# A change to a kernel

A Trainium2 kernel in Tile for eight cores. Each change is traced through the code before it is run; then its result is given, and at the end why.

## The inputs

From the reference program:

~~~python
kernel_name = 'mk_conv_seq_d1_conv_nchw512_3e84c6'
def setup_float32(seed: int = 0):
    np.random.seed(seed)
    _w = jnp.asarray
    def _rec_inputs():
        import jax
        import jax.numpy as jnp
        _gk = jax.random.key(0)
        x = -0.0001732 + 1 * jax.random.normal(jax.random.fold_in(_gk, 1), (4, 512, 48, 48), jnp.float32)
        return x
    x = _rec_inputs()
    def _L0_conv_setup():
        import math
        import jax, jax.numpy as jnp
        import numpy as np
        EPS = 1e-05
        NUM_GROUPS = 32
        def _group_norm(x, scale, bias):
            b, c, h, w = x.shape
            xr = x.reshape(b, NUM_GROUPS, c // NUM_GROUPS, h, w)
            mean = xr.mean(axis=(2, 3, 4), keepdims=True)
            var = xr.var(axis=(2, 3, 4), keepdims=True)
            xn = ((xr - mean) * jax.lax.rsqrt(var + EPS)).reshape(b, c, h, w)
            return xn * scale[None, :, None, None] + bias[None, :, None, None]
        key = jax.random.key(0)
        ks = jax.random.split(key, 4)
        B, C, H, W = (4, 512, 48, 48)
        return {'x': jax.random.normal(ks[0], (B, C, H, W), dtype=jnp.float32), 'gn_scale': jnp.ones((C,), dtype=jnp.float32), 'gn_bias': jnp.zeros((C,), dtype=jnp.float32), 'qkv_w': jax.random.normal(ks[1], (3 * C, C), dtype=jnp.float32) * (1.0 / math.sqrt(C)), 'qkv_b': jnp.zeros((3 * C,), dtype=jnp.float32), 'proj_w': jax.random.normal(ks[2], (C, C), dtype=jnp.float32) * (1.0 / math.sqrt(C)), 'proj_b': jnp.zeros((C,), dtype=jnp.float32), 'num_heads': 8}
    _L0_conv_all = _L0_conv_setup()
    _L0_conv_in = {k: v for k, v in _L0_conv_all.items() if k in ('gn_scale', 'gn_bias', 'qkv_w', 'qkv_b', 'proj_w', 'proj_b', )}
    del _L0_conv_all
    return {
        "x": x,
        "L0_conv_gn_scale": _L0_conv_in["gn_scale"],
        "L0_conv_gn_bias": _L0_conv_in["gn_bias"],
        "L0_conv_qkv_w": _L0_conv_in["qkv_w"],
        "L0_conv_qkv_b": _L0_conv_in["qkv_b"],
        "L0_conv_proj_w": _L0_conv_in["proj_w"],
        "L0_conv_proj_b": _L0_conv_in["proj_b"],
    }
def setup_inputs():
    return {k: jnp.asarray(v).astype(jnp.bfloat16) for k, v in setup_float32(0).items()}
~~~

## The kernel

This version passes the check below. Lines that stand in the diff are not repeated here, as marked.

~~~python
import numpy as np
from concourse import mybir
import concourse.bass as bass
from concourse.libnrt import PhysicalAddress, get_dma_mask_from_physical, logical_to_physical_core_id
from concourse.masks import make_identity
BF = mybir.dt.bfloat16
F16 = mybir.dt.float16
F32 = mybir.dt.float32
I32 = mybir.dt.int32
ACT = mybir.ActivationFunctionType
ALU = mybir.AluOpType
ET = mybir.EngineType
# ... lines 13 to 19 stand in the diff
GROUP = [list(range(8))]
def input_shard_spec():
    return {"x": (("core_a", "core_b"), None, "hbm", None)}
def _phys(arm, rank):
    lg = arm.logical - arm.logical % 8 + rank
    return logical_to_physical_core_id(lg, arm.node_id_4 & 1, trn_type="TRN2")
def _route(arm, rank, engines=16):
    me, to = arm.pa.phys, _phys(arm, rank)
    free = get_dma_mask_from_physical(me, to)
    mine = [e for e in range(16) if free >> e & 1][:engines]
    pa = PhysicalAddress.from_phys(to)
    return dict(pid=pa.pnc, routing_id=pa.rid, dma_engine_mask=sum(1 << e for e in mine)), len(mine)
def kernel(tc, ins, outs):
    nc = tc.nc
    x_in = ins["x"][0].rearrange("(ct p) h w -> p ct (h w)", p=128)
    gsc, gbi = ins["L0_conv_gn_scale"], ins["L0_conv_gn_bias"]
    qkv_w, qkv_b = ins["L0_conv_qkv_w"], ins["L0_conv_qkv_b"]
    proj_w, proj_b = ins["L0_conv_proj_w"], ins["L0_conv_proj_b"]
    out = outs[0]
    import contextlib
    with contextlib.ExitStack() as es:
# ... lines 41 to 52 stand in the diff
        pT = cst.tile([128, 4, 512], BF, name="pT")
# ... lines 54 to 75 stand in the diff
        pw_view = proj_w.rearrange("(o p) c -> p o c", p=128)
# ... lines 77 to 93 stand in the diff
        nc.gpsimd.affine_select(out=Gv, in_=Gv, compare_op=ALU.is_ge, fill=0.0, base=0,
                                pattern=[[-16, 8], [0, 16]], channel_multiplier=1)
        nc.gpsimd.affine_select(out=Gv, in_=Gv, compare_op=ALU.is_ge, fill=0.0, base=15,
                                pattern=[[16, 8], [0, 16]], channel_multiplier=-1)
# ... lines 98 to 120 stand in the diff
                assert n == 16
# ... lines 122 to 349 stand in the diff
~~~

## The check

Each version is built for the chip and then run in the instruction-level simulator with its race detector on. The run must end, and the outputs must be finite and agree with the reference within bounds. A version can fail by a data race, a semaphore race, a deadlock, NaN or inf, wrong values, a read of memory that it has not written, or a refusal by the build. The simulator fills memory that was never written with NaN and refuses most reads of bytes that still belong to an earlier tile. Tile gives a tile its slot at its first write; tiles of one tag take their slots in the order in which the code first writes them, while other ready work may be reordered; a deadlock over slots is found when the kernel is built.

## Change 1, to the kernel above

~~~diff
--- before.py
+++ after.py
@@ -13,7 +13,7 @@
 AX = mybir.AxisListType
 T = 1152
 NT = T // 128
-W = 384
+CHUNKS = [(0, 256), (256, 256), (512, 256), (768, 256), (1024, 128)]
 VW = 65
 KV = T + NT * 2 * VW
 SCALE = float(np.float16(1.0 / np.sqrt(np.sqrt(64.0)))) ** 2
@@ -41,12 +41,12 @@
         P = lambda name, bufs: es.enter_context(tc.sbuf_pool(name=name, bufs=bufs))
         cst = P("cst", 1)
         wpool = P("wnat", 2)
-        ppool = P("pexp", 5)
+        ppool = P("pexp", 9)
         npool = P("norm", 2)
-        apool = P("aT", 2)
-        S_ps = es.enter_context(tc.psum_pool(name="S", bufs=2))
+        spool = P("small", 1)
+        apool = P("aT", 3)
+        S_ps = es.enter_context(tc.psum_pool(name="S", bufs=3))
         A_ps = es.enter_context(tc.psum_pool(name="A", bufs=1))
-        M_ps = es.enter_context(tc.psum_pool(name="M", bufs=2))
         x_sb = cst.tile([128, 4, T], BF, name="x_sb")
         xn = cst.tile([128, 4, T], BF, name="xn")
         wT = [cst.tile([128, 4, 384], BF, name=f"wT{h}") for h in range(4)]
@@ -54,22 +54,18 @@
         q_sb = [cst.tile([128, T], F16, name=f"q{h}") for h in range(4)]
         kv_own = [cst.tile([128, KV], F16, name=f"kvo{h}") for h in range(4)]
         kv_par = [cst.tile([128, KV], F16, name=f"kvp{h}") for h in range(4)]
-        y_sb = [cst.tile([128, 4, W], BF, name=f"y{c}") for c in range(3)]
-        recv = [cst.tile([128, 7, 4 * W], BF, name=f"recv{c}") for c in range(3)]
+        y_sb = [cst.tile([128, 4, w], BF, name=f"y{c}") for c, (_, w) in enumerate(CHUNKS)]
+        recv = [cst.tile([128, 7, 4 * w], BF, name=f"recv{c}") for c, (_, w) in enumerate(CHUNKS)]
         stat = cst.tile([128, 8], F32, name="stat")
         stat_par = cst.tile([128, 8], F32, name="stat_par")
         ident = cst.tile([128, 128], BF, name="ident")
         G = cst.tile([128, 128], F32, name="G")
         vecs = cst.tile([128, 32], F32, name="vecs")
         vb = cst.tile([128, 512], BF, name="vb")
-        bq = cst.tile([128, 8], BF, name="bq")
-        bqf = cst.tile([128, 8], F32, name="bqf")
-        pb = cst.tile([128, 4], BF, name="pb")
-        pbf = cst.tile([128, 4], F32, name="pbf")
-        gsb = cst.tile([128, 8], BF, name="gsb")
-        gsf = cst.tile([128, 8], F32, name="gsf")
+        rows = cst.tile([20, 128], BF, name="rows")
+        colf = cst.tile([128, 20], F32, name="colf")
         cc = es.enter_context(tc.collective(
-            replica_groups=GROUP, sems=8,
+            replica_groups=GROUP, sems=10,
             shared_outs=[stat_par[:]] + [t[:] for t in kv_par] + [t[:] for t in recv]))
         sems = cc.sems
         w_view = qkv_w.rearrange("(s h p) c -> p h s c", s=3, h=4, p=128)
@@ -77,17 +73,22 @@
         for ct in range(4):
             nc.sync.dma_start(out=x_sb[:, ct, :], in_=x_in[:, ct, :])
         wn = [None] * 4
-        def load_w(h, eng):
+        def load_w(h):
             wn[h] = wpool.tile([128, 3, 512], BF, name=f"wn{h}", tag="wn")
-            eng.dma_start(out=wn[h][:], in_=w_view[:, h])
-        load_w(0, nc.scalar)
-        with nc.allow_non_contiguous_dma(reason="small vectors"):
-            nc.scalar.dma_start(out=gsb[:, 0:4], in_=gsc.rearrange("(c p) -> p c", p=128))
-            nc.scalar.dma_start(out=gsb[:, 4:8], in_=gbi.rearrange("(c p) -> p c", p=128))
-            nc.scalar.dma_start(out=bq[:], in_=qkv_b[0:1024].rearrange("(c p) -> p c", p=128))
-            nc.scalar.dma_start(out=pb[:], in_=proj_b.rearrange("(c p) -> p c", p=128))
-            nc.scalar.dma_start(out=vb[:], in_=qkv_b[1024:1536].rearrange("(o c) -> o c", o=1).broadcast_to([128, 512]))
-        load_w(1, nc.sync)
+            nc.sync.dma_start(out=wn[h][:], in_=w_view[:, h])
+        load_w(0)
+        nc.sync.dma_start(out=rows[0:4, :], in_=gsc.rearrange("(c p) -> c p", p=128))
+        nc.sync.dma_start(out=rows[4:8, :], in_=gbi.rearrange("(c p) -> c p", p=128))
+        nc.sync.dma_start(out=rows[8:16, :], in_=qkv_b[0:1024].rearrange("(c p) -> c p", p=128))
+        nc.sync.dma_start(out=rows[16:20, :], in_=proj_b.rearrange("(c p) -> c p", p=128))
+        nc.sync.dma_start(out=vb[:], in_=qkv_b[1024:1536].rearrange("(o c) -> o c", o=1).broadcast_to([128, 512]))
+        load_w(1)
+        pwn = wpool.tile([128, 4, 512], BF, name="pwn", tag="pwn", bufs=1)
+        nc.sync.dma_start(out=pwn[:], in_=pw_view)
+        one = spool.tile([128, 1], F32, name="one")
+        nc.vector.memset(one[:], 1.0)
+        warm = spool.tile([128, 1], F32, name="warm")
+        nc.scalar.activation(out=warm[:], in_=one[:], func=ACT.Sqrt)
         make_identity(nc, ident[:])
         nc.gpsimd.memset(G[:], 1.0 / 32.0)
         Gv = G[:].rearrange("p (g c) -> p g c", c=16)
@@ -98,23 +99,22 @@
         for h in range(4):
             ones = kv_own[h][:, T:].rearrange("p (j d) -> p j d", d=VW)[:, :, 64:65]
             nc.gpsimd.memset(ones, 1.0)
-        bn = npool.tile([128, 3, 3, 6], F32, name="bn")
-        mv = npool.tile([128, 4, 2], F32, name="mv")
-        junk = npool.tile([128, T], BF, name="junk")
-        for ct in (0, 1, 2):
+        bn = spool.tile([128, 4, 3, 6], F32, name="bn")
+        mv = spool.tile([128, 4, 2], F32, name="mv")
+        junk = spool.tile([128, T], BF, name="junk")
+        acc = spool.tile([128, 2], F32, name="acc")
+        sq = spool.tile([128, 4], F32, name="sq")
+        st = stat[:].rearrange("p (c k) -> p c k", k=2)
+        nc.scalar.activation(out=junk[:], in_=x_sb[:, 1, :], func=ACT.Identity, accum_out=acc[:, 0:1])
+        nc.scalar.activation(out=junk[:], in_=x_sb[:, 1, :], func=ACT.Square, accum_out=acc[:, 1:2])
+        for ct in (0, 2, 3):
             for c in range(3):
                 nc.vector.bn_stats(out=bn[:, ct, c, :], in_=x_sb[:, ct, c * 384:(c + 1) * 384])
             nc.vector.bn_aggr(out=mv[:, ct, :], in_=bn[:, ct])
-        acc = npool.tile([128, 2], F32, name="acc")
-        nc.scalar.activation(out=junk[:], in_=x_sb[:, 3, :], func=ACT.Identity, accum_out=acc[:, 0:1])
-        junk2 = npool.tile([128, T], BF, name="junk2")
-        nc.scalar.activation(out=junk2[:], in_=x_sb[:, 3, :], func=ACT.Square, accum_out=acc[:, 1:2])
-        st = stat[:].rearrange("p (c k) -> p c k", k=2)
-        nc.vector.tensor_copy(st[:, 0:3, 0], mv[:, 0:3, 0])
-        sq = npool.tile([128, 4], F32, name="sq")
-        nc.vector.tensor_tensor(out=sq[:, 0:3], in0=mv[:, 0:3, 0], in1=mv[:, 0:3, 0], op=ALU.mult)
-        nc.vector.tensor_tensor(out=st[:, 0:3, 1], in0=sq[:, 0:3], in1=mv[:, 0:3, 1], op=ALU.add)
-        nc.vector.tensor_scalar(out=st[:, 3, :], in0=acc[:], scalar1=1.0 / T, scalar2=None, op0=ALU.mult)
+            nc.vector.scalar_tensor_tensor(out=st[:, ct, 1:2], in0=mv[:, ct, 0:1], scalar=mv[:, ct, 0:1],
+                                           in1=mv[:, ct, 1:2], op0=ALU.mult, op1=ALU.add)
+            nc.gpsimd.tensor_copy(st[:, ct, 0:1], mv[:, ct, 0:1])
+        nc.gpsimd.tensor_scalar(out=st[:, 1, :], in0=acc[:], scalar1=1.0 / T, scalar2=0.0, op0=ALU.mult, op1=ALU.add)
         def send_pair(dst, src, sem):
             for arm in tc.SwitchCoreId([ET.Pool], n=128):
                 r, n = _route(arm, arm.logical % 8 ^ 1)
@@ -122,228 +122,269 @@
                 cc.remote_dma(dst, src, remote_sem=sem, **r)
             cc.wait_inc(sem, 16, acquire=[dst])
         send_pair(stat_par[:], stat[:], sems[0])
-        nc.vector.tensor_copy(gsf[:], gsb[:])
-        nc.vector.tensor_copy(bqf[:], bq[:])
-        nc.vector.tensor_copy(pbf[:], pb[:])
+        def slot(dt=F32, n=512):
+            return S_ps.tile([128, 2, n], dt, name="S", tag="S")
         with tc.manual_schedule(engines={ET.PE, ET.Activation}):
-            def w_transpose(h, s, eng="v"):
-                ps = M_ps.tile([128, 1024], BF, name="wt_ps", tag="m")
+            def w_transpose(h, engs):
+                ps = slot(BF, 1024)
+                psf = ps[:].rearrange("p a b -> p (a b)")
+                for s in range(3):
+                    for ct in range(4):
+                        o = (s * 4 + ct) * 128
+                        nc.tensor.transpose(psf[:, o:o + 128], wn[h][:, s, ct * 128:(ct + 1) * 128], ident[:])
+                for s in range(3):
+                    o = wT[h][:, :, s * 128:(s + 1) * 128]
+                    i = psf[:, s * 512:(s + 1) * 512].rearrange("p (c o) -> p c o", c=4)
+                    if engs[s] == "v":
+                        nc.vector.tensor_copy(o, i)
+                    else:
+                        nc.scalar.copy(o, i)
+            def p_transpose():
+                ps = slot(BF, 1024)
+                psf = ps[:].rearrange("p a b -> p (a b)")
                 for ct in range(4):
-                    nc.tensor.transpose(ps[:, ct * 128:(ct + 1) * 128],
-                                        wn[h][:, s, ct * 128:(ct + 1) * 128], ident[:])
-                o = wT[h][:, :, s * 128:(s + 1) * 128]
-                i = ps[:, 0:512].rearrange("p (c o) -> p c o", c=4)
-                if eng == "v":
-                    nc.vector.tensor_copy(o, i)
-                else:
-                    nc.scalar.copy(o, i)
-            for s in range(3):
-                w_transpose(0, s, "s" if s == 1 else "v")
-            gps = M_ps.tile([128, 512], F32, name="gps", tag="m")
+                    for o in range(4):
+                        nc.tensor.transpose(psf[:, (ct * 4 + o) * 128:(ct * 4 + o + 1) * 128],
+                                            pwn[:, o, ct * 128:(ct + 1) * 128], ident[:])
+                for a in range(2):
+                    nc.vector.tensor_copy(pT[:, 2 * a:2 * a + 2, :].rearrange("p c o -> p (c o)"), ps[:, a, :])
+            cps = slot(BF, 1024)
+            nc.tensor.transpose(cps[:, 0, 0:20], rows[:], ident[0:20, 0:20])
+            nc.scalar.copy(colf[:], cps[:, 0, 0:20])
+            gam, bet, bqk, pbf = colf[:, 0:4], colf[:, 4:8], colf[:, 8:16], colf[:, 16:20]
+            w_transpose(0, "sss")
+            gps = A_ps.tile([128, 512], F32, name="av0")
             nc.tensor.matmul(gps[:, 0:8], lhsT=G[:], rhs=stat[:], start=True, stop=False)
             nc.tensor.matmul(gps[:, 0:8], lhsT=G[:], rhs=stat_par[:], start=False, stop=True)
-            gm = npool.tile([128, 4, 2], F32, name="gm")
+            w_transpose(1, "sss")
+            sm4 = lambda name: spool.tile([128, 4], F32, name=name)
+            gm = spool.tile([128, 4, 2], F32, name="gm")
             nc.vector.tensor_copy(gm[:], gps[:, 0:8].rearrange("p (c k) -> p c k", k=2))
-            msq = npool.tile([128, 4], F32, name="msq")
+            msq, var, sd, rs, ga, mg, nb, gb = map(sm4, ["msq", "var", "sd", "rs", "ga", "mg", "nb", "gb"])
             nc.vector.tensor_tensor(out=msq[:], in0=gm[:, :, 0], in1=gm[:, :, 0], op=ALU.mult)
-            var = npool.tile([128, 4], F32, name="var")
             nc.vector.tensor_tensor(out=var[:], in0=gm[:, :, 1], in1=msq[:], op=ALU.subtract)
             nc.vector.tensor_scalar(out=var[:], in0=var[:], scalar1=0.0, scalar2=1e-5, op0=ALU.max, op1=ALU.add)
-            sd = npool.tile([128, 4], F32, name="sd")
             nc.scalar.activation(out=sd[:], in_=var[:], func=ACT.Sqrt)
-            dummy = npool.tile([128, 4], F32, name="dummy")
-            nc.scalar.activation(out=dummy[:], in_=sd[:], func=ACT.Exp, scale=-1.0)
-            rs = npool.tile([128, 4], F32, name="rs")
+            nc.scalar.activation(out=warm[:], in_=sd[:, 0:1], func=ACT.Exp, scale=-1.0)
+            nc.vector.tensor_tensor(out=mg[:], in0=gm[:, :, 0], in1=gam, op=ALU.mult)
             nc.vector.reciprocal(out=rs[:], in_=sd[:])
-            ga = npool.tile([128, 4], F32, name="ga")
-            nc.vector.tensor_tensor(out=ga[:], in0=rs[:], in1=gsf[:, 0:4], op=ALU.mult)
-            mg = npool.tile([128, 4], F32, name="mg")
-            nc.vector.tensor_tensor(out=mg[:], in0=gm[:, :, 0], in1=ga[:], op=ALU.mult)
-            gb = npool.tile([128, 4], F32, name="gb")
-            nc.vector.tensor_tensor(out=gb[:], in0=gsf[:, 4:8], in1=mg[:], op=ALU.subtract)
-            for c in range(3):
+            nc.vector.tensor_tensor(out=ga[:], in0=rs[:], in1=gam, op=ALU.mult)
+            nc.vector.tensor_tensor(out=nb[:], in0=rs[:], in1=mg[:], op=ALU.mult)
+            nc.vector.tensor_tensor(out=gb[:], in0=bet, in1=nb[:], op=ALU.subtract)
+            def normalize(ct, lo, n):
+                nc.vector.tensor_scalar(out=xn[:, ct, lo:lo + n], in0=x_sb[:, ct, lo:lo + n], scalar1=ga[:, ct:ct + 1],
+                                        scalar2=gb[:, ct:ct + 1], op0=ALU.mult, op1=ALU.add)
+            for lo, n in ((0, 256), (256, 384), (640, 512)):
                 for ct in range(4):
-                    s = slice(c * 384, (c + 1) * 384)
-                    nc.vector.tensor_scalar(out=xn[:, ct, s], in0=x_sb[:, ct, s], scalar1=ga[:, ct:ct + 1],
-                                            scalar2=gb[:, ct:ct + 1], op0=ALU.mult, op1=ALU.add)
-            def qk_proj(h, s, c):
-                ps = M_ps.tile([128, 512], F32, name="qk_ps", tag="m")
+                    normalize(ct, lo, n)
+            HALVES = [(r, slice(r * 64, r * 64 + 64)) for r in range(2)]
+            def qk_proj(h, s, lo, n):
+                ps = slot()
                 for ct in range(4):
-                    nc.tensor.matmul(ps[:, 0:384], lhsT=wT[h][:, ct, s * 128:(s + 1) * 128],
-                                     rhs=xn[:, ct, c * 384:(c + 1) * 384], start=ct == 0, stop=ct == 3)
-                dst = (q_sb if s == 0 else kv_own)[h][:, c * 384:(c + 1) * 384]
-                nc.vector.tensor_scalar(out=dst, in0=ps[:, 0:384], scalar1=bqf[:, s * 4 + h:s * 4 + h + 1],
+                    for r, rw in HALVES:
+                        nc.tensor.matmul(ps[:, r, 0:n], lhsT=wT[h][rw, ct, s * 128:(s + 1) * 128],
+                                         rhs=xn[rw, ct, lo:lo + n], start=ct == 0, stop=ct == 3)
+                dst = (q_sb if s == 0 else kv_own)[h][:, lo:lo + n]
+                tmp = npool.tile([128, 384], F32, name="qk_tmp")
+                nc.vector.tensor_scalar(out=tmp[:, 0:n], in0=ps[:, 0, 0:n], scalar1=bqk[:, s * 4 + h:s * 4 + h + 1],
                                         scalar2=None, op0=ALU.add)
+                nc.vector.tensor_tensor(out=dst, in0=ps[:, 1, 0:n], in1=tmp[:, 0:n], op=ALU.add)
             def v_proj(h, j0, n):
-                ps = M_ps.tile([128, 512], F32, name="v_ps", tag="m")
+                ps = slot()
                 for j in range(n):
                     for ct in range(4):
-                        nc.tensor.matmul(ps[:, j * 128:(j + 1) * 128],
-                                         lhsT=xn[:, ct, (j0 + j) * 128:(j0 + j + 1) * 128],
-                                         rhs=wT[h][:, ct, 256:384], start=ct == 0, stop=ct == 3,
-                                         skip_group_check=True)
+                        for r, rw in HALVES:
+                            nc.tensor.matmul(ps[:, r, j * 128:(j + 1) * 128],
+                                             lhsT=xn[rw, ct, (j0 + j) * 128:(j0 + j + 1) * 128],
+                                             rhs=wT[h][rw, ct, 256:384], start=ct == 0, stop=ct == 3,
+                                             skip_group_check=True)
                 dst = kv_own[h][:, T:].rearrange("p (j e d) -> p j e d", e=2, d=VW)[:, j0:j0 + n, :, 0:64]
-                src = ps[:, 0:n * 128].rearrange("p (j e d) -> p j e d", e=2, d=64)
-                for e in range(2):
-                    b = vb[:, h * 128 + e * 64:h * 128 + e * 64 + 64].rearrange("p (o d) -> p o d", o=1).broadcast_to([128, n, 64])
-                    nc.vector.tensor_tensor(out=dst[:, :, e, :], in0=src[:, :, e, :], in1=b, op=ALU.add)
+                tmp = npool.tile([128, 3, 128], F32, name="v_tmp")
+                b = vb[:, h * 128:h * 128 + 128].rearrange("p (o d) -> p o d", o=1).broadcast_to([128, n, 128])
+                nc.vector.tensor_tensor(out=tmp[:, 0:n, :], in0=ps[:, 0, 0:n * 128].rearrange("p (j d) -> p j d", d=128),
+                                        in1=b, op=ALU.add)
+                nc.vector.tensor_tensor(out=dst, in0=ps[:, 1, 0:n * 128].rearrange("p (j e d) -> p j e d", e=2, d=64),
+                                        in1=tmp[:, 0:n, :].rearrange("p j (e d) -> p j e d", e=2), op=ALU.add)
             def send_kv(h):
                 send_pair(kv_par[h][:], kv_own[h][:], sems[1 + h])
-            units = [(0, 0), (0, 1), (1, 0), (1, 1), (2, 0), (2, 1), (3, 0), (3, 1),
-                     (0, 2), (1, 2), (2, 2), (3, 2)]
-            NS = 18
-            P_t, S_t, AV = {}, {}, {}
-            aT = {}
+            units = [(h, c) for h in range(4) for c in range(3)] + [(h, c) for c in (3, 4) for h in range(4)]
+            P_t, S_t, AV, aT, an_t = {}, {}, {}, {}, {}
+            def steps_of(u):
+                w = CHUNKS[units[u][1]][1]
+                n = 512 // w
+                return [(u, list(range(j, min(j + n, 18)))) for j in range(0, 18, n)]
             def kt(h, j):
                 t = kv_own[h] if j < NT else kv_par[h]
-                jj = j % NT
-                return t[:, jj * 128:(jj + 1) * 128]
+                return t[:, j % NT * 128:(j % NT + 1) * 128]
             def vt(h, j):
                 t = kv_own[h] if j < NT else kv_par[h]
                 return t[:, T:].rearrange("p (j e d) -> p j e d", e=2, d=VW)[:, j % NT]
-            def QK(g):
-                h, c = units[g // NS]
-                j = g % NS
-                s_t = S_ps.tile([128, 2, 512], F32, name="S")
-                S_t[g] = s_t
-                k = kt(h, j)
-                for e in range(2):
-                    r = slice(e * 64, e * 64 + 64)
-                    nc.tensor.matmul(s_t[:, e, 0:W], lhsT=k[r], rhs=q_sb[h][r, c * W:(c + 1) * W],
-                                     start=True, stop=True)
-            def EXP(g):
-                p = ppool.tile([128, 2, W], BF, name="P")
-                P_t[g] = p
-                nc.scalar.activation(out=p[:], in_=S_t.pop(g)[:, :, 0:W], func=ACT.Exp, scale=SCALE)
-            def AVM(g):
-                u = g // NS
+            def QK(st_):
+                u, js = st_
                 h, c = units[u]
-                j = g % NS
-                if j == 0:
+                lo, w = CHUNKS[c]
+                s_t = S_t[u, js[0]] = slot()
+                for i, j in enumerate(js):
+                    k = kt(h, j)
+                    for e, rw in HALVES:
+                        nc.tensor.matmul(s_t[:, e, i * w:(i + 1) * w], lhsT=k[rw], rhs=q_sb[h][rw, lo:lo + w],
+                                         start=True, stop=True, skip_group_check=True)
+            def EXP(st_):
+                u, js = st_
+                n = len(js) * CHUNKS[units[u][1]][1]
+                p = P_t[u, js[0]] = ppool.tile([128, 2, 512], BF, name="P")
+                nc.scalar.activation(out=p[:, :, 0:n], in_=S_t.pop((u, js[0]))[:, :, 0:n], func=ACT.Exp, scale=SCALE)
+            def AVM(st_):
+                u, js = st_
+                h, c = units[u]
+                w = CHUNKS[c][1]
+                nt = w // 128
+                if js[0] == 0:
                     AV[u] = [A_ps.tile([128, 512], F32, name=f"av{r}") for r in range(2)]
-                v = vt(h, j)
-                p = P_t.pop(g)
-                for e in range(2):
-                    for t in range(3):
-                        for r in range(2):
-                            rows = slice(r * 64, r * 64 + 64)
-                            n = e * 3 + t
-                            nc.tensor.matmul(AV[u][r][:, n * VW:(n + 1) * VW],
-                                             lhsT=p[rows, e, t * 128:(t + 1) * 128], rhs=v[rows, e, :],
-                                             start=(j == 0 and n == 0), stop=(j == NS - 1),
-                                             skip_group_check=True)
-            an_t = {}
+                p = P_t.pop((u, js[0]))
+                for i, j in enumerate(js):
+                    v = vt(h, j)
+                    for e in range(2):
+                        for t in range(nt):
+                            n = e * nt + t
+                            o = i * w + t * 128
+                            for r, rw in HALVES:
+                                nc.tensor.matmul(AV[u][r][:, n * VW:(n + 1) * VW], lhsT=p[rw, e, o:o + 128],
+                                                 rhs=v[rw, e, :], start=(j == 0 and n == 0), stop=(j == 17),
+                                                 skip_group_check=True)
+                if js[-1] == 17:
+                    norm(u)
             def norm(u):
+                nt = CHUNKS[units[u][1]][1] // 128
+                n = 2 * nt
                 a0, a1 = AV.pop(u)
-                tmp = npool.tile([128, 390], F32, name="tmp")
-                nc.vector.tensor_copy(tmp[:], a1[:, 0:390])
-                sm = npool.tile([128, 6, VW], F32, name="sm")
-                nc.vector.tensor_tensor(out=sm[:].rearrange("p n d -> p (n d)"), in0=a0[:, 0:390], in1=tmp[:], op=ALU.add)
-                rec = npool.tile([128, 6, 1], F32, name="rec")
-                nc.vector.reciprocal(out=rec[:], in_=sm[:, :, 64:65])
-                an = npool.tile([128, 3, 2, 64], BF, name="an")
-                nc.vector.tensor_tensor(out=an[:].rearrange("p t e d -> p e t d"),
-                                        in0=sm[:, :, 0:64].rearrange("p (e t) d -> p e t d", e=2),
-                                        in1=rec[:].rearrange("p (e t) o -> p e t o", e=2).broadcast_to([128, 2, 3, 64]),
+                tmp = npool.tile([128, 4 * VW], F32, name="tmp")
+                nc.vector.tensor_copy(tmp[:, 0:n * VW], a1[:, 0:n * VW])
+                sm = npool.tile([128, 4, VW], F32, name="sm")
+                nc.vector.tensor_tensor(out=sm[:, 0:n].rearrange("p n d -> p (n d)"), in0=a0[:, 0:n * VW],
+                                        in1=tmp[:, 0:n * VW], op=ALU.add)
+                rec = npool.tile([128, 4, 1], F32, name="rec")
+                nc.vector.reciprocal(out=rec[:, 0:n], in_=sm[:, 0:n, 64:65])
+                an = an_t[u] = npool.tile([128, 2, 2, 64], BF, name="an")
+                nc.vector.tensor_tensor(out=an[:, 0:nt].rearrange("p t e d -> p e t d"),
+                                        in0=sm[:, 0:n, 0:64].rearrange("p (e t) d -> p e t d", e=2),
+                                        in1=rec[:, 0:n].rearrange("p (e t) o -> p e t o", e=2).broadcast_to([128, 2, nt, 64]),
                                         op=ALU.mult)
-                an_t[u] = an
             def a_transpose(u):
                 h, c = units[u]
+                w = CHUNKS[c][1]
                 if c not in aT:
-                    aT[c] = apool.tile([128, 4, W], BF, name="aT")
+                    aT[c] = apool.tile([128, 4, 256], BF, name="aT")
                 an = an_t.pop(u)
-                ps = M_ps.tile([128, 1024], BF, name="at_ps", tag="m")
-                for t in range(3):
-                    nc.tensor.transpose(ps[:, t * 128:(t + 1) * 128],
+                ps = slot(BF, 1024)
+                for t in range(w // 128):
+                    nc.tensor.transpose(ps[:, 0, t * 128:(t + 1) * 128],
                                         an[:, t].rearrange("p e d -> p (e d)"), ident[:])
-                nc.vector.tensor_copy(aT[c][:, h, :], ps[:, 0:W])
-            pwn = wpool.tile([128, 4, 512], BF, name="pwn")
-            nc.sync.dma_start(out=pwn[:], in_=pw_view)
-            def p_transpose(o):
-                ps = M_ps.tile([128, 1024], BF, name="pt_ps", tag="m")
-                for ct in range(4):
-                    nc.tensor.transpose(ps[:, ct * 128:(ct + 1) * 128],
-                                        pwn[:, o, ct * 128:(ct + 1) * 128], ident[:])
-                nc.vector.tensor_copy(pT[:, :, o * 128:(o + 1) * 128],
-                                      ps[:, 0:512].rearrange("p (c o) -> p c o", c=4))
-            def out_proj(c, oc):
-                ps = M_ps.tile([128, 512], F32, name="o_ps", tag="m")
-                for h in range(4):
-                    nc.tensor.matmul(ps[:, 0:W], lhsT=pT[:, h, oc * 128:(oc + 1) * 128],
-                                     rhs=aT[c][:, h, :], start=h == 0, stop=h == 3)
-                nc.vector.scalar_tensor_tensor(out=y_sb[c][:, oc, :], in0=ps[:, 0:W], scalar=pbf[:, oc:oc + 1],
-                                               in1=x_sb[:, oc, c * W:(c + 1) * W], op0=ALU.add, op1=ALU.add)
+                nc.vector.tensor_copy(aT[c][:, h, 0:w], ps[:, 0, 0:w])
+            def out_proj(c, oc0, noc):
+                lo, w = CHUNKS[c]
+                ps = slot()
+                for i in range(noc):
+                    oc = oc0 + i
+                    for h in range(4):
+                        for r, rw in HALVES:
+                            nc.tensor.matmul(ps[:, r, i * w:(i + 1) * w], lhsT=pT[rw, h, oc * 128:(oc + 1) * 128],
+                                             rhs=aT[c][rw, h, 0:w], start=h == 0, stop=h == 3, skip_group_check=True)
+                tmp = npool.tile([128, 4, 128], F32, name="o_tmp")
+                tv = tmp[:].rearrange("p a b -> p (a b)")
+                for i in range(noc):
+                    oc = oc0 + i
+                    nc.vector.scalar_tensor_tensor(out=tv[:, i * w:(i + 1) * w], in0=ps[:, 0, i * w:(i + 1) * w],
+                                                   scalar=pbf[:, oc:oc + 1], in1=x_sb[:, oc, lo:lo + w],
+                                                   op0=ALU.add, op1=ALU.add)
+                nc.vector.tensor_tensor(out=y_sb[c][:, oc0:oc0 + noc, :].rearrange("p o w -> p (o w)"),
+                                        in0=ps[:, 1, 0:noc * w], in1=tv[:, 0:noc * w], op=ALU.add)
             def gather(c):
+                lo, w = CHUNKS[c]
                 sem = sems[5 + c]
-                total = 0
                 for arm in tc.SwitchCoreId([ET.Pool, ET.SP], n=512):
                     rank = arm.logical % 8
                     if rank == 0:
                         total = 0
                         for r in range(1, 8):
-                            me, to = _phys(arm, r), arm.pa.phys
-                            total += bin(get_dma_mask_from_physical(me, to)).count("1")
+                            total += bin(get_dma_mask_from_physical(_phys(arm, r), arm.pa.phys)).count("1")
                         cc.wait_inc(sem, total, acquire=[recv[c][:]])
                         for r in range(8):
                             o = out[r // 2].rearrange("(oc p) h w -> p oc (h w)", p=128)
-                            o = o[:, :, r % 2 * T + c * W: r % 2 * T + (c + 1) * W]
+                            o = o[:, :, r % 2 * T + lo: r % 2 * T + lo + w]
                             src = y_sb[c][:] if r == 0 else recv[c][:, r - 1, :].rearrange("p (oc w) -> p oc w", oc=4)
                             nc.sync.dma_start(out=o, in_=src)
                     else:
                         rt, n = _route(arm, 0)
                         cc.remote_dma(recv[c][:, rank - 1, :], y_sb[c][:].rearrange("p o w -> p (o w)"),
                                       remote_sem=sem, **rt)
+            allsteps = [steps_of(u) for u in range(len(units))]
+            seq = allsteps[0][:4] + allsteps[1][:4] + allsteps[0][4:] + allsteps[1][4:]
+            for u in range(2, len(units)):
+                seq += allsteps[u]
+            avseq = [s for u in range(len(units)) for s in allsteps[u]]
+            pos = {(s[0], s[1][0]): i for i, s in enumerate(seq)}
+            last = {u: max(pos[s[0], s[1][0]] for s in allsteps[u]) for u in range(len(units))}
             fill = {}
             def at(step, fn, *a):
                 fill.setdefault(step, []).append((fn, a))
-            at(0, qk_proj, 0, 1, 1)
-            at(1, v_proj, 0, 4, 4)
-            at(2, qk_proj, 0, 1, 2)
-            at(3, v_proj, 0, 8, 1)
-            at(3, send_kv, 0)
-            at(8, qk_proj, 0, 0, 1)
+            at(0, v_proj, 0, 3, 3)
+            at(1, qk_proj, 0, 1, 640, 384)
+            at(1, qk_proj, 0, 1, 1024, 128)
+            at(2, v_proj, 0, 6, 3)
+            at(2, send_kv, 0)
+            at(2, qk_proj, 0, 0, 256, 384)
+            at(9, qk_proj, 0, 0, 640, 384)
             for h in range(1, 4):
-                b = (h - 1) * 36 + 10
+                b = (h - 1) * 27 + 4
                 if h > 1:
-                    at(b - 6, load_w, h, nc.sync)
-                for s in range(3):
-                    at(b + s, w_transpose, h, s)
-                at(b + 4, qk_proj, h, 1, 0)
-                at(b + 6, qk_proj, h, 1, 1)
-                at(b + 8, qk_proj, h, 1, 2)
-                at(b + 10, v_proj, h, 0, 4)
-                at(b + 12, v_proj, h, 4, 4)
-                at(b + 14, v_proj, h, 8, 1)
-                at(b + 14, send_kv, h)
-                at(b + 16, qk_proj, h, 0, 0)
-                at(b + 20, qk_proj, h, 0, 1)
-            for o in range(4):
-                at(101 + 2 * o, p_transpose, o)
-                at(112 + 3 * o, qk_proj, o, 0, 2)
+                    at(b - 10, load_w, h)
+                    at(b - 2, w_transpose, h, "vvv")
+                at(b + 2, qk_proj, h, 1, 0, 384)
+                at(b + 4, qk_proj, h, 1, 384, 384)
+                at(b + 6, qk_proj, h, 1, 768, 384)
+                at(b + 8, v_proj, h, 0, 3)
+                at(b + 10, v_proj, h, 3, 3)
+                at(b + 12, v_proj, h, 6, 3)
+                at(b + 12, send_kv, h)
+                at(b + 15, qk_proj, h, 0, 0, 384)
+                at(b + 18, qk_proj, h, 0, 384, 384)
+            at(85, p_transpose)
+            at(89, qk_proj, 0, 0, 1024, 128)
+            for h in range(1, 4):
+                at(89 + 3 * h, qk_proj, h, 0, 768, 384)
             for u in range(len(units) - 1):
-                at((u + 1) * NS + 3, a_transpose, u)
-            for c, b in ((0, 7 * NS + 5), (1, 8 * NS + 5)):
-                for oc in range(4):
-                    at(b + 3 * oc, out_proj, c, oc)
-                at(b + 10, gather, c)
-            qk_proj(0, 0, 0)
-            qk_proj(0, 1, 0)
-            QK(0)
-            v_proj(0, 0, 4)
-            total = len(units) * NS
-            for g in range(total):
-                EXP(g)
-                if g + 1 < total:
-                    if g + 1 in (3, 6):
-                        pass
-                for fn, a in fill.get(g, []):
+                at(last[u] + 3, a_transpose, u)
+            for c in range(4):
+                b = last[max(u for u in range(len(units)) if units[u][1] == c)] + 5
+                at(b, out_proj, c, 0, 2)
+                at(b + 2, out_proj, c, 2, 2)
+                at(b + 2, gather, c)
+            qk_proj(0, 0, 0, 256)
+            qk_proj(0, 1, 0, 256)
+            QK(seq[0])
+            qk_proj(0, 1, 256, 384)
+            v_proj(0, 0, 3)
+            QK(seq[1])
+            n = len(seq)
+            ai = 0
+            for g in range(n):
+                EXP(seq[g])
+                if g + 2 < n:
+                    QK(seq[g + 2])
+                k = 0
+                while ai < n and pos[avseq[ai][0], avseq[ai][1][0]] <= g - 1 and k < 2:
+                    AVM(avseq[ai])
+                    ai += 1
+                    k += 1
+                for fn, a in fill.pop(g, []):
                     fn(*a)
-                if g + 1 < total:
-                    QK(g + 1)
-                AVM(g)
-                if g % NS == NS - 1:
-                    norm(g // NS)
+            while ai < n:
+                AVM(avseq[ai])
+                ai += 1
+            for g in sorted(fill):
+                for fn, a in fill[g]:
+                    fn(*a)
             a_transpose(len(units) - 1)
-            for oc in range(4):
-                out_proj(2, oc)
-            gather(2)
+            out_proj(4, 0, 4)
+            gather(4)
~~~

### Trace

1. Hunks in order.
 - Constants: `W = 384` becomes `CHUNKS`, widths 256 four times and then 128.
 - Pools: `pexp` 9, new `small`, `aT` 3, `S` 3 slots, `A` 1, and `M` removed.
 - `y_sb` and `recv`: five tiles each. `rows` and `colf` replace the small vectors. `sems=10`.
 - Loads: all go on `nc.sync`; `pwn` gets its own tag.
 - Statistics: `ct` 1 goes to the scalar engine; 0, 2 and 3 use `bn_stats`; some small operations move to gpsimd.
 - Main block: `slot()` serves every PSUM use but `gps` and the `av0`/`av1` tiles, on tag `S`; projections are split into 64-row halves.
 - Schedule: `seq`, `avseq` and `pos` are new, `QK` runs two steps ahead, and the `at(...)` numbers change.

2. PSUM space. `slot()` is `[128, 2, 512]` F32, or `[128, 2, 1024]` BF, so 4 KiB or two banks. Three slots take 6 banks; `av0` and `av1` take one each. The total is 8 of 8. `gps` takes the name `av0` and is copied to `gm` before unit 0 writes there. It fits.

3. SBUF space, bytes per partition, padded to 32.
 - `cst`: `x_sb`, `xn`, `q_sb`, `y_sb` 4 x 9216 = 36864; `wT` 12288; `pT` 4096; eight KV tiles of 4644, padded to 4672, 37376; `recv` 4 x 14336 + 7168 = 64512; small tiles 2336. Sum 157472.
 - `wnat`: 2 x 3072 + 4096 = 10240.
 - `pexp`: 9 x 2048 = 18432.
 - `norm`: 2 x (1056 + 1056 + 32 + 512 + 1536 + 1536 + 2048) = 15552.
 - `aT`: 3 x 2048 = 6144.
 - `small`: about 3040.
 - Total 210880, against about 208 KiB, which the Trainium skill's SBUF page gives as usable on trn2. About 2 KiB remain, so the printed tiles fit.

4. Row halves. Do two row tiles write one bank? In `qk_proj`, `v_proj` and `out_proj`, half `r` writes `ps[:, r, ...]`, a bank of its own. In `AVM`, half `r` writes `AV[u][r]`. In `QK`, head `e` writes `s_t[:, e, ...]`. The Trainium skill's PSUM page says different row tiles must not write the same bank together, and none do here. On flags: in `v_proj` each column group ends before the next `start`, and a later `start` clears bits, not data. `AVM` starts only at `j == 0 and n == 0`, so the other columns find clear bits and overwrite. Closed.

5. New vectors. `rows[0:4]`, `[4:8]`, `[8:16]` and `[16:20]` fill all 20 rows before the transpose; the output is `cps[:, 0, 0:20]` and `colf` is copied from it on the scalar engine. `gam`, `bet`, `bqk` and `pbf` slice those 20 columns. Every gpsimd operand added is in SBUF. `st[:, ct, :]` is written for 0, 2, 3 and separately for 1. Closed.

6. Weights. `w_transpose(0, "sss")` and `w_transpose(1, "sss")` run at the start. For h = 2, b = 31: load at 21, transpose at 29. For h = 3, b = 58: load at 48, transpose at 56. Each `wn` slot was consumed by then.

7. First trips of the main loop. `CHUNKS[0]` has w = 256, so a step holds 2 key tiles: `allsteps[0]` is [0,1], [2,3], [4,5], [6,7], [8,9], and so on to [16,17]. `seq` begins with four steps of unit 0, then four of unit 1. Before the loop:
 - `qk_proj(0, 0, 0, 256)` writes q columns 0..255.
 - `qk_proj(0, 1, 0, 256)` writes k columns 0..255. `QK(seq[0])` reads tiles 0 and 1, k columns 0..255. Written.
 - `qk_proj(0, 1, 256, 384)` writes k columns 256..639.
 - `QK(seq[1])` reads tiles 2 and 3, columns 256..511. Written.

8. Trip g = 0. `EXP(seq[0])`, then `QK(seq[g + 2])`, that is `seq[2]` = unit 0, tiles [4,5]. `kt(0, 4)` reads k columns 512..639, which are written. `kt(0, 5)` reads `kv_own[0][:, 640:768]`. Who writes 640..767? Only `at(1, qk_proj, 0, 1, 640, 384)`, and fills run at `for fn, a in fill.pop(g, [])`, after `QK`, in trip g = 1. The fill of trip 0 is `v_proj(0, 3, 3)`, which writes the V part only. The other printed write to `kv_own[0]` is the `ones` memset beyond column T. So the read comes a whole trip before its writer.

9. Could a scheduler rescue it? Dependencies follow the order in which the code issues accesses, so the later write is ordered after this read as a write-after-read. `engines={ET.PE, ET.Activation}` is scheduled by hand too, so the projection's matmuls stay behind this `QK` on PE. No rescue.

10. Trips g = 1 and 2. At g = 1, `QK(seq[3])` reads tiles 6 and 7, columns 768..1023, and the fill that writes 640..1023 again follows it in the same trip. At g = 2, `QK(seq[4])` is unit 1, which reads q columns 256..511; the writer `at(2, qk_proj, 0, 0, 256, 384)` follows that `QK` too. All three have one cause: `QK` runs two steps ahead while these fill numbers come a trip or two late.

11. Effect. The bytes were never written, so they hold NaN. Were the read let through, the scores of tile 5 would become NaN, `EXP` would pass this into `P`, and `AVM` would carry it into unit 0's sums. The first event is the unwritten read at PE, before any NaN result.

12. `P` slots. At g = 13, 14 tiles have been issued and 8 consumed, so 6 are live, under 9. `S` slots: at trip g the live scores are g+1 and g+2, leaving one slot for fills, whose release comes from Vector. No cycle found.

13. `an` and `aT`. `AVM` of a unit's last step runs at `last[u] + 1`; `a_transpose` comes at `last[u] + 3`, so `an_t[u]` exists. `aT[3]` first appears at 119, after `out_proj(0, 2, 2)` at 96. Gather semaphores are `sems[5]` to `sems[9]`, inside 10. These close.

14. Weighing. The space sum leaves little room but fits. The read of `kv_own[0][:, 640:768]` in trip 0 comes before its only writer on every schedule, and the same happens in trips 1 and 2. The forecast is failure by a read of never-written memory; the same fault could instead be reported as NaN, since the unwritten bytes hold NaN.

Verdict before the run: it reads memory that it has not written, or goes out of bounds (chance of passing: 3 in 100).

### Result

The version read memory that it had not written, or went out of bounds.

~~~text
concourse.bass_interp.WorkerFailure: Worker process crashed during simulation: 1 (exit code 1), 2 (exit code 1), 3 (exit code 1), 4 (exit code 1), 5 (exit code 1), 6 (exit code 1), 7 (exit code 1), 8 (exit code 1)
Worker 1 raised RuntimeError: Attempt to read data for sbuf tensor kvo0_129 (id: 17) accessed memory that's uninitialized
(The other workers' errors are in this exception's `raised`, and on stderr.)
~~~

## Trying a fix

Steps 8 and 10 found it: `kvo0_129` is `kv_own[0]`, whose columns 640 to 767 `QK(seq[2])` reads in trip 0. Their writer must be issued before the loop, and `qk_proj(0, 0, 256, 384)` by trip 1, ahead of unit 1's q read in trip 2.

~~~diff
--- before.py
+++ after.py
@@ -330,9 +330,8 @@
                 fill.setdefault(step, []).append((fn, a))
             at(0, v_proj, 0, 3, 3)
-            at(1, qk_proj, 0, 1, 640, 384)
             at(1, qk_proj, 0, 1, 1024, 128)
             at(2, v_proj, 0, 6, 3)
             at(2, send_kv, 0)
-            at(2, qk_proj, 0, 0, 256, 384)
+            at(1, qk_proj, 0, 0, 256, 384)
             at(9, qk_proj, 0, 0, 640, 384)
             for h in range(1, 4):
@@ -367,4 +366,5 @@
             v_proj(0, 0, 3)
             QK(seq[1])
+            qk_proj(0, 1, 640, 384)
             n = len(seq)
             ai = 0
~~~

Columns 640 to 1023 of k are now issued before `QK(seq[2])` and `QK(seq[3])`, and q columns 256 to 639 before `QK(seq[4])`. Tile 8 is read in trip 6, after its writer in trip 1; later heads have larger margins. No space is added. The projection takes the third `S` slot while two scores are live, and Vector frees it. A slot cycle or a hidden fault later in the run is the remaining risk, and a small one. Chance of passing: 88 in 100.

The patched version passed the check.

The run bears out the patched order; which hunk was needed no run tested alone, and the patched version was not run on a chip. It cures the fault: both writers are now issued before their readers. It gives up filling k columns 640..1023 from within the loop; columns 768..1023 alone could have waited for trip 0's fill. Running the fills before `QK(seq[g + 2])` would cover the q and `QK(seq[3])` reads, but not `QK(seq[2])` without an earlier step number.

## Why change 1 failed

A write must be issued before its reader: the rule follows from the code's order, which Tile's dependencies keep, and from the checker's refusal. Before the change the fills of a trip ran ahead of `QK(g + 1)`, and `qk_proj, 0, 1, 1` stood at step 0, so each key tile was written before its first read. A chip would be harmed too: by the code's order the matmul takes bytes the projection has not produced, so the scores would be wrong (not run).

The trace in hindsight. Step 8 decided it, and steps 9 and 10 hold. Step 8 also says "The other printed write to `kv_own[0]` is the `ones` memset beyond column T"; false, since `at(1, qk_proj, 0, 1, 1024, 128)` writes columns 1024..1151, the projections before the loop write columns 0..639, and the `v_proj` calls write the V part. None covers 640..767, so the finding stands. Step 10's q read is one that the failing run's message does not show; the patched version moves its writer to trip 1, but no run tested that move alone. The result settles between unwritten read and NaN, the doubt left in step 14.

To carry over. When a change makes a software pipeline issue its reads further ahead, or puts the reads before the fill work of a trip, recompute for the first trips which columns each read needs and in which trip, before or after it, their writer is issued.
